# A change to a kernel

A Trainium2 kernel in raw Bass. Each change is traced through the code before it is run; then its result is given, and at the end why.

## The inputs

The reference program's inputs, by name, type and shape:

~~~text
x: float32 [6250, 256]
src: int32 [106250]
dst: int32 [106250]
edge_attr_64: float32 [106250, 64]
L0_gnn_W: float32 [256, 256]
L0_gnn_A: float32 [1, 576]
L1_gnn_W_in: float32 [256, 256]
L1_gnn_b_in: float32 [256]
L1_gnn_W_agg: float32 [3, 256, 256]
L1_gnn_W_self: float32 [3, 256, 256]
L1_gnn_b_hid: float32 [3, 256]
L1_gnn_W_out: float32 [256, 256]
L1_gnn_b_out: float32 [256]
L2_gnn_W_f: float32 [128, 256]
L2_gnn_W_b: float32 [128, 256]
L2_gnn_bias_param: float32 [256]
L3_gnn_W: float32 [256, 256]
~~~

## The kernel

This version passes the check below. Parts that the changes do not touch are left out, as marked.

~~~python
import concourse.bass as bass
from concourse import mybir
from contextlib import ExitStack
FP32 = mybir.dt.float32
I32 = mybir.dt.int32
BF16 = mybir.dt.bfloat16
ALU = mybir.AluOpType
ACT = mybir.ActivationFunctionType
AX = mybir.AxisListType
P = 128
N_NODES = 6250
N_EDGES = 106250
F = 256
E_DIM = 64
NT = -(-N_NODES // P)
NPAD = NT * P
LAST = N_NODES - (NT - 1) * P
J = 8
GE = P * J
NG = -(-N_EDGES // GE)
# ... lines 21 to 24 left out
BIG = 2.0 ** 126
# ... lines 26 to 29 left out
ALPHA = 0.2
def copy(eng, out, in_):
    return eng.tensor_scalar(out, in_, 1.0, None, ALU.mult)
# ... lines 33 to 36 left out
class Chain:
    def __init__(self, eng, sem, base=0):
        self.eng, self.sem, self.base, self.n = eng, sem, base, 0
    def __call__(self, ins):
        self.n += 1
        ins.then_inc(self.sem, 1)
        self.eng.wait_ge(self.sem, self.base + self.n)
class Kernel:
# ... lines 45 to 47 left out
        sb, dram = self.sb, self.dram
# ... lines 49 to 55 left out
        self.bounds = sb("bounds", [1, 2, 2, NG], I32)
        self.ident = sb("ident", [P, P], FP32)
        self.ones = sb("ones", [P, P], FP32)
        self.before = sb("before", [P, P], FP32)
        self.col = sb("col", [P, P], FP32)
        self.node_id = sb("node_id", [P, NT], FP32)
        self.tile_no = sb("tile_no", [P, NT], FP32)
        self.neg_base = sb("neg_base", [P, NT], FP32)
    def sb(self, name, shape, dt):
        return self.ctx.enter_context(self.nc.sbuf_tensor(name, shape, dt))
    def ps(self, name, shape, dt):
        return self.ctx.enter_context(self.nc.psum_tensor(name, shape, dt))
    def sem(self, scope, name):
        if scope not in self.scopes:
            self.scopes[scope] = handles = []
            scope.callback(self.nc.all_engine_barrier)
            scope.callback(self.nc.clear_and_free_semaphores, handles)
        self.scopes[scope].append(self.nc.alloc_semaphore(name))
        return self.scopes[scope][-1]
    def dram(self, name, shape, dt):
        return self.nc.dram_tensor(name, shape, dt, kind="Internal").ap()
    def constants(self):
        nc = self.nc
        with ExitStack() as c:
# ... lines 80 to 88 left out
            def _(pool):
                pool.memset(self.ident[:, :], 0.0).then_inc(filled, 1)
# ... lines 91 to 102 left out
            def _(dve):
                dve.wait_ge(ids_made, 3)
                dve.tensor_copy(self.col[:, :], iot[:, :]).then_inc(cast, 1)
                dve.tensor_copy(self.neg_base[:, :], iob[:, :]).then_inc(cast, 1)
# ... lines 107 to 109 left out
    def edges(self):
# ... lines 111 to 116 left out
        rec, place, logit_e = self.rec, self.place, self.logit_e
        with ExitStack() as c:
            def sb(name, shape, dt):
                return c.enter_context(nc.sbuf_tensor(name, shape, dt))
            def sem(name):
                return self.sem(c, name)
# ... lines 123 to 141 left out
            attr_free, steps, tile_steps, attr_steps = sem("attr_free"), sem("steps"), sem("tile_steps"), sem("attr_steps")
# ... lines 143 to 145 left out
            def _(sp):
# ... lines 147 to 157 left out
                sp.dma_start(self.rec_by_dst.rearrange("(g p j) c -> p g (j c)", p=P, j=J),
                             rec[:, :, :, :].rearrange("p g j c -> p g (j c)")).then_inc(stored, 16)
                sp.wait_ge(loaded, 16 * n_loads)
                sp.dma_start(self.key_row.rearrange("(g p j) -> p g j", p=P, j=J), ids[:, 1, :, :]).then_inc(stored, 16)
                with sp.Fori(0, (NG - 2) // 2) as i:
                    for q in range(2):
                        sp.wait_ge(attr_free, i * 2 + (q + 1))
                        sp.dma_start(at[:, q, :, :].rearrange("p j d -> p (j d)"),
                                     attr_full[bass.ds(i * 2 + q, 1), :, :].rearrange("g p x -> (g p) x")
# ... lines 167 to 179 left out
            def _(dve):
                dve.memset(ids[:, :, NG - 1, :], PAD_NODE).then_inc(padded, 1)
                dve.sem_inc(attr_free, 2)
                dve.wait_ge(loaded, 16 * n_loads)
                for w in range(2):
                    dve.tensor_copy(rec[:, :, :, w], ids[:, w, :, :]).then_inc(packed, 1)
                step = Chain(dve, steps)
# ... lines 187 to 191 left out
                with dve.Fori(0, NT) as b:
                    dve.tensor_scalar(is_b[:, :], tile_f[:, :], self.tile_no[:, bass.ds(b, 1)], 0.0,
                                      ALU.is_equal, ALU.add, accum_out=counts[:, bass.ds(b, 1)]).then_inc(tile_steps, 1)
# ... lines 195 to 197 left out
                step(dve.tensor_tensor_scan(upto[:, :], ones_s[:, 0:NT], total[:, :], 0.0, ALU.mult, ALU.add))
                step(dve.tensor_tensor(start[:, :], upto[:, :], total[:, :], ALU.subtract))
                step(dve.tensor_tensor(start[:, :], start[:, :], pc[:, 0, 0:NT], ALU.add))
                step(dve.tensor_scalar(start[:, :], start[:, :], 1.0, None, ALU.subtract))
                with dve.Fori(0, NT) as b:
                    tstep = Chain(dve, tile_steps, b * 4 + NT)
                    tile_no = self.tile_no[:, bass.ds(b, 1)]
                    tstep(dve.tensor_scalar(is_b[:, :], tile_f[:, :], tile_no, None, ALU.is_equal))
                    tstep(dve.tensor_tensor_scan(run[:, :], ones_s[:, :], is_b[:, :], start[:, bass.ds(b, 1)],
                                                 ALU.mult, ALU.add))
                    tstep(dve.tensor_tensor(here[:, :], is_b[:, :], run[:, :], ALU.mult))
                    tstep(dve.tensor_tensor(place_f[:, :], place_f[:, :], here[:, :], ALU.add))
                step(dve.tensor_copy(place[:, :], place_f[:, :]))
                dve.wait_ge(consts, 16)
                def logits(g, q, wait, base):
                    dve.wait_ge(attr_in[q], wait)
                    astep = Chain(dve, attr_steps, base)
                    astep(dve.tensor_tensor(prod[:, :, :], at[:, q, :, :],
                                            a_e[:, None, :].to_broadcast([P, J, E_DIM]), ALU.mult))
                    dve.sem_inc(attr_free, 1)
                    astep(dve.tensor_reduce(logit_e[:, bass.ds(g, 1), :].rearrange("p g j -> p (g j)"),
                                            prod[:, :, :], AX.X, ALU.add))
# ... lines 220 to 230 left out
    def ranges(self, order):
        nc = self.nc
        rec_dram = (self.rec_by_dst, self.rec_by_src)[order]
        with ExitStack() as c:
            def sb(name, shape, dt):
                return c.enter_context(nc.sbuf_tensor(f"{name}{order}", shape, dt))
            def sem(name):
                return self.sem(c, f"{name}{order}")
            rec = sb("rg_rec", [P, NG, J, 2], I32)
# ... lines 240 to 243 left out
            pT = c.enter_context(nc.psum_tensor(f"rg_pT{order}", [P, 2, P], FP32))
            pR = c.enter_context(nc.psum_tensor(f"rg_pR{order}", [1, 2, P], FP32))
            got, steps, turned, found = sem("rg_got"), sem("rg_steps"), sem("rg_turned"), sem("rg_found")
            block = c.enter_context(nc.Block())
            @block.sync
            def _(sp):
                sp.dma_start(rec[:, :, :, :].rearrange("p g j c -> p g (j c)"),
                             rec_dram.rearrange("(g p j) c -> p g (j c)", p=P, j=J)).then_inc(got, 16)
            @block.vector
            def _(dve):
                step = Chain(dve, steps)
                dve.wait_ge(got, 16)
                step(dve.tensor_copy(key[:, :, :], rec[:, :, :, 1 - order]))
                step(dve.tensor_reduce(ext[:, 0, :], key[:, :, :], AX.X, ALU.min))
                step(dve.tensor_reduce(ext[:, 1, :], key[:, :, :], AX.X, ALU.max))
                dve.wait_ge(turned, 1)
                step(dve.tensor_reduce(ext_t[:, 0:1], pT[0:NG, 0, :], AX.X, ALU.min))
                step(dve.tensor_reduce(ext_t[:, 1:2], pT[0:NG, 1, :], AX.X, ALU.max))
                step(dve.tensor_scalar(ext_t[:, 1:2], ext_t[:, 1:2], float(P), None, ALU.add))
                dve.wait_ge(turned, 2)
                step(dve.tensor_copy(ext_i[:, :, :], pR[:, :, 0:NG]))
                shift = P.bit_length() - 1
                dve.tensor_scalar(self.bounds[0:1, order, :, :], ext_i[:, :, :], shift, None,
# ... lines 267 to 269 left out
            def _(pe):
                pe.wait_ge(steps, 3)
                nc.tensor.transpose(pT[0:NG, 0, :], ext[:, 0, :], self.ident[:, :])
                nc.tensor.transpose(pT[0:NG, 1, :], ext[:, 1, :], self.ident[:, :]).then_inc(turned, 1)
                pe.wait_ge(steps, 6)
                nc.tensor.transpose(pR[:, 0, 0:NG], ext_t[:, 0:1], self.ident[0:NG, 0:NG])
                nc.tensor.transpose(pR[:, 1, 0:NG], ext_t[:, 1:2], self.ident[0:NG, 0:NG]).then_inc(turned, 1)
    def tiles_of_group(self, eng, order, g):
        return (eng.value_load(self.bounds[0:1, order, 0, bass.ds(g, 1)], min_val=0, max_val=NT - 1),
                eng.value_load(self.bounds[0:1, order, 1, bass.ds(g, 1)], min_val=1, max_val=NT))
    def aggregate(self, name, order, table, width, acc, at, zero, count=None):
# ... lines 281 to 283 left out
        R, GS = 4, 2
        SL, LAG = 4, 2
        tw = table.shape[1]
        with ExitStack() as c:
            def sb(nm, shape, dt):
                return c.enter_context(nc.sbuf_tensor(f"{name}_{nm}", shape, dt))
            def sem(nm):
                return self.sem(c, f"{name}_{nm}")
            rec = sb("rec", [P, R, J, 2], I32)
            rows = sb("rows", [P, GS, J, tw], BF16)
            krel = sb("krel", [P, J], FP32)
            hot = sb("hot", [P, SL * J, P], BF16)
            one = sb("one", [P, 1], BF16)
            sums = c.enter_context(nc.psum_tensor(f"{name}_sums", [P, SL * 512], FP32))
            if count is not None:
                members = c.enter_context(nc.psum_tensor(f"{name}_members", [P, SL * 512], FP32))
# ... lines 300 to 303 left out
            pool_turns = sem("pool_turns")
            hot_ready, sums_ready, steps, zeroed, added = sem("hot_ready"), sem("sums_ready"), sem("steps"), sem("zeroed"), sem("added")
# ... lines 306 to 308 left out
            def _(sp):
                with sp.Fori(0, NG // R) as i:
                    for s in range(R):
                        sp.wait_ge(rec_free, i * R + (s + 1))
                        sp.wait_ge(rec_used, i * R + (s + 1))
                        sp.dma_start(rec[:, s, :, :].rearrange("p j c -> p (j c)"),
                                     recs[bass.ds(i * R + s, 1), :, :].rearrange("g p x -> (g p) x")).then_inc(rec_in[s], 16)
            @block.gpsimd
            def _(pool):
                with pool.Fori(0, NG // R) as i:
                    for s in range(R):
# ... lines 320 to 322 left out
                        pool.sem_inc(pool_turns, 1)
                        for j in range(J):
                            pool.indirect_dma_start(
                                out=rows[:, q, j, :], out_offset=None, in_=table,
                                in_offset=bass.IndirectOffsetOnAxis(ap=rec[:, s, j, order:order + 1], axis=0),
                            ).then_inc(rows_in[q][j], 16)
            @block.vector
            def _(dve):
                dve.memset(one[:, :], 1.0).then_inc(zeroed, 1)
                dve.memset(sums[:, (SL - LAG) * 512:SL * 512], 0.0).then_inc(zeroed, 1)
                if zero:
                    dve.memset(acc[:, :, at:at + width], 0.0).then_inc(zeroed, 1)
                if count is not None:
                    dve.memset(members[:, (SL - LAG) * 512:SL * 512], 0.0).then_inc(zeroed, 1)
                    dve.memset(count[:, :], 0.0).then_inc(zeroed, 1)
                dve.wait_ge(zeroed, n_zeroed)
                dve.sem_inc(rec_free, R)
                dve.sem_inc(added, LAG)
                dve.sem_inc(hot_ready, 1)
                npair = dve.alloc_register(f"{name}_dve_pairs")
                slot = dve.alloc_register(f"{name}_dve_slot")
                old_slot = dve.alloc_register(f"{name}_dve_old_slot")
                tiles = [dve.alloc_register(f"{name}_dve_tile{k}") for k in range(LAG)]
                dve.reg_mov(npair, 0)
                dve.reg_mov(slot, 0)
                dve.reg_mov(old_slot, SL - LAG)
                for r in tiles:
                    dve.reg_mov(r, 0)
                def add_old(n, sl, b):
                    cell = acc[:, bass.ds(b, 1), at:at + width].rearrange("p a w -> p (a w)")
                    dve.wait_ge(added, n + LAG)
                    if count is not None:
                        many = count[:, bass.ds(b, 1)]
                        dve.tensor_tensor(many, many, members[:, bass.ds(sl * 512, 1)], ALU.add).then_inc(steps, 1)
                    dve.tensor_tensor(cell, cell, sums[:, bass.ds(sl * 512, width)], ALU.add).then_inc(added, 1)
                K = 2 if count is not None else 1
                with dve.Fori(0, NG // R) as i:
                    for s in range(R):
                        dve.wait_ge(rec_in[s], i * 16 + 16)
                        lo, hi = self.tiles_of_group(dve, order, i * R + s)
                        with dve.Fori(lo, hi) as b:
                            n = dve.snap(npair)
                            sl = dve.snap(slot, min_val=0, max_val=SL - 1)
                            old = dve.snap(old_slot, min_val=0, max_val=SL - 1)
                            b_old = dve.snap(tiles[0], min_val=0, max_val=NT - 1)
                            dve.wait_ge(hot_ready, n + 1)
                            dve.tensor_scalar(krel[:, :], rec[:, s, :, 1 - order], self.neg_base[:, bass.ds(b, 1)],
                                              None, ALU.add).then_inc(steps, 1)
                            dve.wait_ge(steps, n * K + 1)
                            dve.tensor_tensor(hot[:, bass.ds(sl * J, J), :], self.col[:, None, :].to_broadcast([P, J, P]),
                                              krel[:, :, None].to_broadcast([P, J, P]), ALU.is_equal).then_inc(hot_ready, 1)
                            dve.wait_ge(sums_ready, n + 1)
                            add_old(n, old, b_old)
                            for r, newer in zip(tiles, tiles[1:]):
                                dve.reg_mov(r, newer)
                            dve.reg_mov(tiles[-1], b)
                            dve.reg_add(npair, npair, 1)
                            dve.reg_alu(slot, npair, SL - 1, ALU.bitwise_and)
                            dve.reg_add(old_slot, npair, SL - LAG)
                            dve.reg_alu(old_slot, old_slot, SL - 1, ALU.bitwise_and)
                        dve.sem_inc(rec_free, 1)
                for r in tiles:
                    n = dve.snap(npair)
                    old = dve.snap(old_slot, min_val=0, max_val=SL - 1)
                    b_old = dve.snap(r, min_val=0, max_val=NT - 1)
                    dve.wait_ge(sums_ready, n + 1)
                    if count is not None:
                        dve.sem_inc(steps, 1)
                    add_old(n, old, b_old)
                    dve.reg_add(npair, npair, 1)
                    dve.reg_add(old_slot, npair, SL - LAG)
                    dve.reg_alu(old_slot, old_slot, SL - 1, ALU.bitwise_and)
                n = dve.snap(npair)
                dve.wait_ge(added, n + LAG)
                if count is not None:
                    dve.wait_ge(steps, n * K)
                dve.sem_inc(rec_free, 1)
            @block.tensor
            def _(pe):
                pe.wait_ge(zeroed, n_zeroed)
                pe.sem_inc(rows_free, GS)
                pe.sem_inc(rec_used, R)
                pe.sem_inc(sums_ready, LAG)
                npair = pe.alloc_register(f"{name}_pe_pairs")
                slot = pe.alloc_register(f"{name}_pe_slot")
                pe.reg_mov(npair, 0)
                pe.reg_mov(slot, 0)
                with pe.Fori(0, NG // R) as i:
                    for s in range(R):
                        q = s % GS
                        lo, hi = self.tiles_of_group(pe, order, i * R + s)
                        with pe.Fori(lo, hi) as b:
                            n = pe.snap(npair)
                            sl = pe.snap(slot, min_val=0, max_val=SL - 1)
                            pe.wait_ge(added, n + 1)
                            pe.wait_ge(hot_ready, n + 2)
                            out = sums[:, bass.ds(sl * 512, width)]
                            for j in range(J):
                                pe.wait_ge(rows_in[q][j], (i * (R // GS) + (s // GS + 1)) * 16)
                                hot_j = hot[:, bass.ds(sl * J + j, 1), :].rearrange("p a n -> p (a n)")
                                for part in range(3):
                                    last = nc.tensor.matmul(out, hot_j, rows[:, q, j, part * width:(part + 1) * width],
                                                            start=(j == 0 and part == 0), stop=(j == J - 1 and part == 2))
                                if count is not None:
                                    last = nc.tensor.matmul(members[:, bass.ds(sl * 512, 1)], hot_j, one[:, :],
                                                            start=(j == 0), stop=(j == J - 1))
                            last.then_inc(sums_ready, 1)
                            pe.reg_add(npair, npair, 1)
                            pe.reg_alu(slot, npair, SL - 1, ALU.bitwise_and)
                        pe.wait_ge(sums_ready, pe.snap(npair) + LAG)
                        pe.sem_inc(rows_free, 1)
                        pe.sem_inc(rec_used, 1)
    def attention(self, acc, a_dst, degree):
        nc = self.nc
        table, rec_all, place, logit_e = self.tab_z, self.rec, self.place, self.logit_e
        recs = self.rec_by_dst.rearrange("(g p j) c -> g p (j c)", p=P, j=J)
        R, GS = 4, 2
        with ExitStack() as c:
            def sb(nm, shape, dt):
                return c.enter_context(nc.sbuf_tensor(f"at_{nm}", shape, dt))
            def ps(nm, shape):
                return c.enter_context(nc.psum_tensor(f"at_{nm}", shape, FP32))
            def sem(nm):
                return self.sem(c, f"at_{nm}")
            rec = sb("rec", [P, R, J, 2], I32)
            keys = sb("keys", [P, GS, GE], I32)
            rows = sb("rows", [P, GS, J, W0], FP32)
            moved = sb("moved", [P, GS, J, 2], I32)
# ... lines 451 to 489 stand in the diff
                    for s in range(R):
                        q = s % GS
                        sp.wait_ge(rec_free, i * R + (s + 1))
                        sp.dma_start(rec[:, s, :, :].rearrange("p j c -> p (j c)"),
                                     recs[bass.ds(i * R + s, 1), :, :].rearrange("g p x -> (g p) x")).then_inc(rec_in[s], 16)
                        sp.wait_ge(keys_free, i * R + (s + 1))
                        sp.dma_start(keys[:, q, :],
                                     self.key_row.rearrange("(g e) -> g e", e=GE)[bass.ds(i * R + s, 1), :]
                                     .to_broadcast([P, GE])).then_inc(keys_in[q], 16)
            @block.gpsimd
            def _(pool):
                def scatter(g, q, reused):
                    if reused is not None:
                        pool.wait_ge(sent[q], reused)
                    pool.tensor_copy(moved[:, q, :, :], rec_all[:, bass.ds(g, 1), :, :].rearrange("p g j c -> p (g j) c")
                                     ).then_inc(copied, 1)
                    pool.tensor_copy(target[:, q, :], place[:, bass.ds(g * J, J)]).then_inc(copied, 1)
                    pool.wait_ge(copied, g * 2 + 2)
                    pool.sem_inc(pool_turns, 1)
                    for j in range(J):
                        pool.indirect_dma_start(
                            out=self.rec_by_src, in_=moved[:, q, j, :], in_offset=None,
                            out_offset=bass.IndirectOffsetOnAxis(ap=target[:, q, j:j + 1], axis=0),
                        ).then_inc(sent[q], 16)
                def gather(g, s, q, rec_at):
                    pool.wait_ge(rec_in[s], rec_at)
                    pool.wait_ge(rows_free, g + 1)
                    pool.sem_inc(pool_turns, 1)
                    for j in range(J):
                        pool.indirect_dma_start(
                            out=rows[:, q, j, :], out_offset=None, in_=table,
                            in_offset=bass.IndirectOffsetOnAxis(ap=rec[:, s, j, 0:1], axis=0),
                        ).then_inc(rows_in[q], 16)
                for s in range(R):
                    gather(s, s, s % GS, 16)
                    scatter(s, s % GS, None if s < GS else 16 * J * (s // GS))
                with pool.Fori(1, NG // R) as i:
                    for s in range(R):
                        gather(i * R + s, s, s % GS, i * 16 + 16)
                        scatter(i * R + s, s % GS, (i * (R // GS) + s // GS) * (16 * J))
                for q in range(GS):
                    pool.wait_ge(sent[q], 16 * J * (NG // GS))
            @block.vector
            def _(dve):
                dve.memset(acc[:, :, :], 0.0).then_inc(zeroed, 1)
# ... lines 535 to 545 stand in the diff
                        g = i * R + s
                        dve.wait_ge(rec_in[s], i * 16 + 16)
                        dve.wait_ge(rows_in[q], (i * (R // GS) + (s // GS + 1)) * (16 * J))
                        dve.tensor_tensor(u[:, :], rows[:, q, :, C_SRC],
# ... lines 550 to 614 stand in the diff
                        g = i * R + s
                        lo, hi = limits(pe, g)
# ... lines 617 to 639 stand in the diff
        nk = len(terms)
        with ExitStack() as c:
            def sb(nm, shape, dt):
                return c.enter_context(nc.sbuf_tensor(f"{name}_{nm}", shape, dt))
            def sem(nm):
                return self.sem(c, f"{name}_{nm}")
            xin = sb("xin", [P, 2, nk, F], FP32)
            xT = sb("xT", [P, 2, 2 * nk, P], FP32)
            weights, vecs, loads = [], [], []
            for k, (_, w) in enumerate(terms):
                if w.shape[0] == F:
                    weights.append(sb(f"w{k}", [P, 2, F], FP32))
                    loads.append((weights[k][:, :, :], w.rearrange("(c k) n -> k c n", k=P)))
                else:
                    weights.append(w)
            for k, v in enumerate(vectors):
                vecs.append(sb(f"v{k}", [P, v.shape[0]], FP32))
                loads.append((vecs[k][:, :], row_on_all(v)))
            buf = {nm: sb(nm, [P, 2] + shape, dt) for nm, shape, dt in bufs}
            pT = c.enter_context(nc.psum_tensor(f"{name}_pT", [P, 2, 4, P], FP32))
            pY = c.enter_context(nc.psum_tensor(f"{name}_pY", [P, 2, 512], FP32))
            loaded, prepared, fetched, turned, xT_ready = sem("loaded"), sem("prepared"), sem("fetched"), sem("turned"), sem("xT_ready")
            y_ready, finished, psteps, fsteps = sem("y_ready"), sem("finished"), sem("psteps"), sem("fsteps")
            stored = [sem(f"stored{s}") for s in range(2)]
            block = c.enter_context(nc.Block())
            def over_tiles(eng, body):
                body(0, 0, None)
                body(1, 1, None)
                with eng.Fori(1, NT // 2 - 1) as i:
# ... lines 669 to 673 left out
            def _(sp):
                for dst, src in loads:
                    sp.dma_start(dst, src).then_inc(loaded, 16)
                def body(t, s, used):
                    sp.wait_ge(finished, t + 1)
                    for rows, part in stores:
                        sp.dma_start(rows.rearrange("(b p) f -> b p f", p=P)[bass.ds(t, 1), :, :]
# ... lines 681 to 686 left out
            def _(dve):
                def prep(t):
# ... lines 689 to 691 left out
                    dve.sem_inc(prepared, 1)
                def body(t, s, used):
# ... lines 694 to 701 left out
                    dve.sem_inc(finished, 1)
# ... lines 703 to 708 left out
            def _(act):
# ... lines 710 to 716 left out
                def body(t, s, used):
                    act.wait_ge(turned, t + 1)
# ... lines 719 to 723 left out
            def _(pe):
                def turn(t, s):
                    pe.wait_ge(fetched, (t + 1) * nk)
                    for k in range(nk):
                        for h in range(2):
                            last = nc.tensor.transpose(pT[:, s, 2 * k + h, :], xin[:, s, k, h * P:(h + 1) * P],
                                                       self.ident[:, :])
                    last.then_inc(turned, 1)
                def body(t, s, used):
# ... lines 733 to 737 left out
                    for k in range(nk):
                        for h in range(2):
                            last = nc.tensor.matmul(pY[:, s, 0:F], xT[:, s, 2 * k + h, :], weights[k][:, h, :],
                                                    start=(k == 0 and h == 0), stop=(k == nk - 1 and h == 1))
                    last.then_inc(y_ready, 1)
# ... lines 743 to 749 left out
            def sem(nm):
                return self.sem(c, f"{name}_{nm}")
# ... lines 752 to 771 left out
    def moments(self, dve, step, t):
        step(copy(dve, self.xt[:, :], tile(self.x, t)))
        step(dve.bn_stats(self.bn[:, 0:6], self.xt[:, :]))
        dve.sem_inc(self.dve_turns, 1)
        step(dve.bn_aggr(self.bn[:, 6:8], self.bn[:, 0:6]))
        step(copy(dve, tile(self.moment, t), self.bn[:, 6:8]))
    def inverse_deviation(self, name):
        nc = self.nc
        with ExitStack() as c:
            added, rooted, inverted = (self.sem(c, f"{name}_{nm}") for nm in ("added", "rooted", "inverted"))
# ... lines 782 to 784 left out
            def _(dve):
                dve.tensor_scalar(var, var, EPS, None, ALU.add).then_inc(added, 1)
# ... lines 787 to 790 left out
            def _(act):
                act.wait_ge(added, 1)
                act.activation(var, var, ACT.Sqrt).then_inc(rooted, 1)
    def normalize(self, dve, step, t):
        x = tile(self.x, t)
        step(dve.tensor_scalar(x, x, self.moment[:, bass.ds(t, 1), 0], self.moment[:, bass.ds(t, 1), 1],
                               ALU.subtract, ALU.mult))
    def split(self, dve, step, parts, v, width):
        r = self.rest[:, 0:width]
        step(copy(dve, parts[0], v))
        step(dve.tensor_tensor(r, v, parts[0], ALU.subtract))
        step(dve.tensor_copy(parts[1], r))
        step(dve.tensor_tensor(parts[2], r, parts[1], ALU.subtract))
    def load_nodes(self):
        nc = self.nc
        x, w_z, w_f, w_b = (self.ins[n] for n in ("x", "L0_gnn_W", "L2_gnn_W_f", "L2_gnn_W_b"))
        with ExitStack() as c:
            wr = c.enter_context(nc.sbuf_tensor("ln_w", [P, 4, F], FP32))
            pw = c.enter_context(nc.psum_tensor("ln_pw", [P, 4, 2, P], FP32))
            cleared, nodes_in, w_in, turned, kept = (self.sem(c, f"ln_{n}")
                                                     for n in ("cleared", "nodes_in", "w_in", "turned", "kept"))
# ... lines 812 to 822 left out
            def _(dve):
                dve.memset(self.x[:, NT - 1, :], 0.0).then_inc(cleared, 1)
                dve.wait_ge(turned, 1)
# ... lines 826 to 830 left out
            def _(pe):
                pe.wait_ge(w_in, 48)
                for m in range(4):
                    for h in range(2):
                        last = nc.tensor.transpose(pw[:, m, h, :], wr[:, m, h * P:(h + 1) * P], self.ident[:, :])
                last.then_inc(turned, 1)
    def degree_factors(self):
        nc = self.nc
        with ExitStack() as c:
            steps, rooted = (self.sem(c, f"df_{n}") for n in ("steps", "rooted"))
# ... lines 841 to 844 left out
            def _(dve):
                step = Chain(dve, steps)
                step(dve.tensor_scalar(self.r_in[:, :], self.deg_src[:, :], 1.0, None, ALU.add))
                step(dve.tensor_scalar(self.r_out[:, :], self.deg_dst[:, :], 1.0, None, ALU.add))
# ... lines 849 to 854 left out
                step(dve.tensor_tensor(self.r_dst[:, :], safe[:, :], some[:, :], ALU.mult))
# ... lines 856 to 858 left out
            def _(act):
                act.wait_ge(steps, 4)
                for a in (self.r_in, self.r_out, safe):
                    act.activation(a[:, :], a[:, :], ACT.Sqrt).then_inc(rooted, 1)
    def finish_nodes(self):
        nc = self.nc
        CH = 7
        with ExitStack() as c:
            steps, stored = (self.sem(c, f"fn_{n}") for n in ("steps", "stored"))
            block = c.enter_context(nc.Block())
            @block.vector
            def _(dve):
                with dve.Fori(0, NT) as t:
                    step = Chain(dve, steps, t)
                    self.normalize(dve, step, t)
            @block.sync
            def _(sp):
                for b in range(0, NT - CH, CH):
                    sp.wait_ge(steps, b + CH)
# ... lines 878 to 880 left out
                sp.wait_ge(steps, NT)
# ... lines 882 to 885 left out
def tile(a, t):
    return a[:, bass.ds(t, 1), :].rearrange("p b f -> p (b f)")
def build(nc, ins, out):
    with ExitStack() as ctx:
        k = Kernel(nc, ctx, ins, out)
        sb = k.sb
        k.x = sb("x", [P, NT, F], FP32)
        k.acc = acc = sb("acc", [P, NT, F + 1], FP32)
        k.moment = sb("moment", [P, NT, 2], FP32)
        k.bn = sb("bn", [P, 8], FP32)
        k.dve_turns = ctx.enter_context(nc.semaphore("dve_turns"))
# ... lines 897 to 909 left out
        with ExitStack() as c:
            def scoped(name, shape, dt):
                return c.enter_context(nc.sbuf_tensor(name, shape, dt))
            k.rec = scoped("rec_all", [P, NG, J, 2], I32)
            k.place = scoped("place", [P, S], I32)
            k.logit_e = scoped("logit_e", [P, NG, J], FP32)
            a_dst = scoped("a_dst", [P, NT], FP32)
            k.edges()
            k.ranges(0)
            def finish_z(dve, step, t, y, buf, vec):
# ... lines 920 to 922 left out
                step(dve.tensor_tensor(k.tmp[:, :], z, vec[0][:, :], ALU.mult))
                step(dve.tensor_reduce(buf["row"][:, C_SRC:C_SRC + 1], k.tmp[:, :], AX.X, ALU.add))
                step(dve.tensor_tensor(k.tmp[:, :], z, vec[1][:, :], ALU.mult))
                step(dve.tensor_reduce(a_dst[:, bass.ds(t, 1)], k.tmp[:, :], AX.X, ALU.add))
            k.product("z", [(k.x, k.w_z)], [ins["L0_gnn_A"][0, 0:F], ins["L0_gnn_A"][0, F:2 * F]], finish_z, 6,
                      bufs=[("row", [W0], FP32)], stores=[(k.tab_z, lambda b, s: b["row"][:, s, :])])
            k.attention(acc, a_dst, k.deg_dst)
        k.ranges(1)
        def softmax_setup(dve, step):
            step(dve.tensor_scalar(acc[:, :, F], acc[:, :, F], 2.0 ** -100, None, ALU.max))
            step(dve.reciprocal(acc[:, :, F], acc[:, :, F]))
        def add_attention(dve, step, t, vec):
            x = tile(k.x, t)
            step(dve.scalar_tensor_tensor(x, tile(acc, t)[:, 0:F], acc[:, bass.ds(t, 1), F], x, ALU.mult, ALU.add))
        k.statistics("s0", add_attention, 1, softmax_setup)
        with ExitStack() as c:
# ... lines 939 to 944 left out
            def finish_in(dve, step, t, y, buf, vec):
                step(dve.tensor_tensor(tile(h, t), y, vec[0][:, :], ALU.add))
# ... lines 947 to 949 left out
            def mean(dve, step, t):
                a = tile(acc, t)[:, 0:F]
                step(dve.tensor_scalar(a, a, k.mean_src[:, bass.ds(t, 1)], None, ALU.mult))
            def finish_layer(dve, step, t, y, buf, vec):
                step(dve.tensor_tensor(k.tmp[:, :], y, vec[0][:, :], ALU.add))
                step(dve.tensor_scalar(tile(h, t), k.tmp[:, :], 0.0, None, ALU.max))
                k.split(dve, step, three(buf["parts"]), tile(h, t), F)
            for layer in range(3):
                k.aggregate(f"h{layer}", 1, k.tab_h[layer], F, acc, 0, True, count=k.deg_src if layer == 0 else None)
                if layer == 0:
                    k.degree_factors()
                k.product(f"l{layer}", [(acc, ins["L1_gnn_W_agg"][layer]), (h, ins["L1_gnn_W_self"][layer])],
# ... lines 962 to 964 left out
            def finish_out(dve, step, t, y, buf, vec):
                x = tile(k.x, t)
                step(dve.tensor_tensor(k.tmp[:, :], y, vec[0][:, :], ALU.add))
                step(dve.tensor_tensor(x, x, k.tmp[:, :], ALU.add))
# ... lines 969 to 971 left out
        def finish_fb(dve, step, t, y, buf, vec):
            for w, r in enumerate((k.r_out, k.r_in)):
                a = tile(acc, t)[:, w * H:(w + 1) * H]
                step(dve.tensor_scalar(a, y[:, w * H:(w + 1) * H], r[:, bass.ds(t, 1)], None, ALU.mult))
# ... lines 976 to 980 left out
        k.aggregate("f", 1, k.tab_fb[0], H, acc, 0, False)
        k.aggregate("b", 0, k.tab_fb[1], H, acc, H, False)
        def add_fb(dve, step, t, vec):
            x = tile(k.x, t)
            for w, r in enumerate((k.r_in, k.r_out)):
                cols = slice(w * H, (w + 1) * H)
# ... lines 987 to 1020 left out
~~~

## The check

Each version is built for the chip and then run in the instruction-level simulator with its race detector on. The run must end, and the outputs must be finite and agree with the reference within bounds. A version can fail by a data race, a semaphore race, a deadlock, NaN or inf, wrong values, a read of memory that it has not written, or a refusal by the build. The simulator fills memory that was never written with NaN and refuses most reads of bytes that still belong to an earlier tile. The race detector takes semaphore waits and drains, with what follows from them, as order. Queue order serves between TensorE's matmuls and transposes, except in the row-tile case below; on another engine it does not order a compute instruction's write after an earlier compute instruction's read, whatever the distance. It also counts as data races, when nothing orders them, two engines on one PSUM bank and 32-partition quadrant, reads included; two matmuls from different row tiles of one tiling mode into one bank and quadrant; and two Pool instructions in which different Q7 cores both read or both write the same 16 partitions, the cores being counted from each operand's start partition. A wait on an engine's compute instruction covers its earlier compute instructions. Most reads of SBUF or PSUM bytes last written under another tensor's name are refused, padding included.

## Change 1, to the kernel above

~~~diff
--- before.py
+++ after.py
@@ -451,39 +451,39 @@
             target = sb("target", [P, GS, J], I32)
             u = sb("u", [P, J], FP32)
             pen = sb("pen", [P, J, P], FP32)
-            enters = sb("enters", [P, J, P], FP32)
-            junk = sb("junk", [P, J, P], FP32)
-            hot_w = sb("hot_w", [P, J, P], FP32)
+            logit = sb("logit", [P, J, P], FP32)
+            leaky = sb("leaky", [P, J, P], FP32)
+            w = sb("w", [P, J, P], FP32)
+            w_e = sb("w_e", [P, J, P], FP32)
+            enters = sb("enters", [P, J, P], BF16)
             umax = sb("umax", [P, NT], FP32)
             mrun = sb("mrun", [P, NT], FP32)
             tmax = sb("tmax", [P, 1], FP32)
             lin = sb("lin", [P, 1], FP32)
-            adm = sb("adm", [P, 2], FP32)
+            mnew = sb("mnew", [P, 1], FP32)
+            mneg = sb("mneg", [P, 1], FP32)
             fell = sb("fell", [P, 1], FP32)
             keep = sb("keep", [P, 1], FP32)
+            keep_old = sb("keep_old", [P, 1], FP32)
+            wsum = sb("wsum", [P, 1], FP32)
             joined = sb("joined", [P, 1], FP32)
-            lg = sb("lg", [P, J], FP32)
-            lr = sb("lr", [P, J], FP32)
-            w = sb("w", [P, J], FP32)
-            krel = sb("krel", [P, J], FP32)
             u_on_nodes = ps("u_on_nodes", [P, J, P])
-            looked = ps("looked", [P, J, 64])
-            sums = ps("sums", [P, 512])
+            w_turned = ps("w_turned", [P, J, P])
+            sums = ps("sums", [P, 2 * 512])
             rec_in = [sem(f"rec_in{s}") for s in range(R)]
             rows_in = [sem(f"rows_in{s}") for s in range(GS)]
             keys_in = [sem(f"keys_in{s}") for s in range(GS)]
             sent = [sem(f"sent{s}") for s in range(GS)]
             rec_free, rows_free, keys_free = sem("rec_free"), sem("rows_free"), sem("keys_free")
             copied, zeroed, steps, u_ready, ub_ready = sem("copied"), sem("zeroed"), sem("steps"), sem("u_ready"), sem("ub_ready")
-            pen_ready, enters_ready, adm_ready, looked_up = sem("pen_ready"), sem("enters_ready"), sem("adm_ready"), sem("looked_up")
-            fell_ready, keep_ready, arg_ready, w_ready = sem("fell_ready"), sem("keep_ready"), sem("arg_ready"), sem("w_ready")
-            hot_ready, sums_ready = sem("hot_ready"), sem("sums_ready")
-            pool_turns, pe_turns, act_turns = sem("pool_turns"), sem("pe_turns"), sem("act_turns")
+            pen_ready, logit_ready, m_ready, fell_ready = sem("pen_ready"), sem("logit_ready"), sem("m_ready"), sem("fell_ready")
+            leaky_ready, w_ready, keep_ready, counted = sem("leaky_ready"), sem("w_ready"), sem("keep_ready"), sem("counted")
+            turned, w_e_ready, sums_ready, added = sem("turned"), sem("w_e_ready"), sem("sums_ready"), sem("added")
+            pool_turns, dve_turns = sem("pool_turns"), sem("dve_turns")
             block = c.enter_context(nc.Block())
-            K = 15
+            K = 7
             def limits(eng, g):
-                return (eng.value_load(self.bounds[0:1, 0, 0, bass.ds(g, 1)], min_val=0, max_val=NT - 1),
-                        eng.value_load(self.bounds[0:1, 0, 1, bass.ds(g, 1)], min_val=1, max_val=NT))
+                return self.tiles_of_group(eng, 0, g)
             @block.sync
             def _(sp):
                 with sp.Fori(0, NG // R) as i:
@@ -535,11 +535,22 @@
                 dve.memset(umax[:, :], -BIG).then_inc(zeroed, 1)
                 dve.memset(mrun[:, :], -BIG).then_inc(zeroed, 1)
                 dve.memset(degree[:, :], 0.0).then_inc(zeroed, 1)
-                dve.wait_ge(zeroed, 4)
+                dve.memset(sums[:, 512:1024], 0.0).then_inc(zeroed, 1)
+                dve.memset(keep_old[:, :], 1.0).then_inc(zeroed, 1)
+                dve.wait_ge(zeroed, 6)
                 dve.sem_inc(rec_free, R)
                 dve.sem_inc(keys_free, GS)
+                dve.sem_inc(added, 1)
                 npair = dve.alloc_register("at_dve_pairs")
+                slot = dve.alloc_register("at_dve_slot")
+                last_b = dve.alloc_register("at_dve_tile")
                 dve.reg_mov(npair, 0)
+                dve.reg_mov(slot, 0)
+                dve.reg_mov(last_b, 0)
+                def add_last(sl, b):
+                    cell = acc[:, bass.ds(b, 1), 0:F].rearrange("p a w -> p (a w)")
+                    return dve.scalar_tensor_tensor(cell, cell, keep_old[:, :], sums[:, bass.ds((1 - sl) * 512, F)],
+                                                    ALU.mult, ALU.add)
                 with dve.Fori(0, NG // R) as i:
                     for s in range(R):
                         q = s % GS
@@ -550,65 +561,90 @@
                                           logit_e[:, bass.ds(g, 1), :].rearrange("p g j -> p (g j)"), ALU.add).then_inc(u_ready, 1)
                         dve.wait_ge(u_ready, g + 1)
                         dve.wait_ge(keys_in[q], (i * (R // GS) + (s // GS + 1)) * 16)
-                        dve.wait_ge(ub_ready, g + 1)
                         lo, hi = limits(dve, g)
                         with dve.Fori(lo, hi) as b:
                             n = dve.snap(npair)
+                            sl = dve.snap(slot, min_val=0, max_val=1)
+                            b_last = dve.snap(last_b, min_val=0, max_val=NT - 1)
                             step = Chain(dve, steps, n * K)
                             at_b = bass.ds(b, 1)
+                            dve.wait_ge(counted, n + 1)
+                            dve.wait_ge(logit_ready, n + 1)
                             dve.tensor_scalar(pen[:, :, :], keys[:, q, :].rearrange("p (e j) -> p j e", j=J),
                                               self.node_id[:, at_b], -BIG, ALU.not_equal, ALU.mult).then_inc(pen_ready, 1)
                             dve.wait_ge(pen_ready, n + 1)
-                            step(dve.tensor_tensor(junk[:, :, :], u_on_nodes[:, :, :], pen[:, :, :], ALU.add))
-                            step(dve.tensor_reduce(tmax[:, :], junk[:, :, :], AX.XY, ALU.max))
+                            dve.wait_ge(ub_ready, g + 1)
+                            dve.wait_ge(leaky_ready, n + 1)
+                            dve.sem_inc(dve_turns, 1)
+                            dve.tensor_tensor_reduce(out=logit[:, :, :], in0=u_on_nodes[:, :, :], in1=pen[:, :, :], scale=1.0,
+                                                     scalar=-BIG, op0=ALU.add, op1=ALU.max,
+                                                     accum_out=tmax[:, :]).then_inc(logit_ready, 1)
+                            dve.wait_ge(logit_ready, n + 2)
                             step(dve.tensor_tensor(umax[:, at_b], umax[:, at_b], tmax[:, :], ALU.max))
-                            step(copy(dve, adm[:, 0:1], a_dst[:, at_b]))
                             step(dve.tensor_tensor(lin[:, :], umax[:, at_b], a_dst[:, at_b], ALU.add))
-                            step(dve.scalar_tensor_tensor(adm[:, 1:2], lin[:, :], ALPHA, lin[:, :], ALU.mult, ALU.max))
-                            step(dve.tensor_tensor(fell[:, :], mrun[:, at_b], adm[:, 1:2], ALU.subtract))
-                            step(copy(dve, mrun[:, at_b], adm[:, 1:2]))
-                            step(dve.tensor_scalar(krel[:, :], rec[:, s, :, 1], self.neg_base[:, at_b], None, ALU.add))
-                            dve.wait_ge(looked_up, n + 1)
-                            step(dve.tensor_tensor(lg[:, :], u[:, :], looked[:, :, 0], ALU.add))
-                            step(dve.scalar_tensor_tensor(lr[:, :], lg[:, :], ALPHA, lg[:, :], ALU.mult, ALU.max))
-                            step(dve.tensor_tensor(lr[:, :], lr[:, :], looked[:, :, 1], ALU.subtract))
-                            step(dve.tensor_scalar(lr[:, :], lr[:, :], 0.0, None, ALU.min))
-                            dve.wait_ge(w_ready, n + 1)
-                            for j in range(J):
-                                last = dve.tensor_scalar(hot_w[:, j, :], self.col[:, :], krel[:, j:j + 1], w[:, j:j + 1],
-                                                         ALU.is_equal, ALU.mult)
-                            last.then_inc(hot_ready, 1)
-                            dve.wait_ge(enters_ready, n + 1)
+                            step(dve.scalar_tensor_tensor(mnew[:, :], lin[:, :], ALPHA, lin[:, :], ALU.mult, ALU.max))
+                            dve.tensor_scalar(mneg[:, :], mnew[:, :], -1.0, None, ALU.mult).then_inc(m_ready, 1)
+                            dve.tensor_tensor(fell[:, :], mrun[:, at_b], mnew[:, :], ALU.subtract).then_inc(fell_ready, 1)
+                            dve.wait_ge(fell_ready, n + 1)
+                            step(copy(dve, mrun[:, at_b], mnew[:, :]))
+                            dve.wait_ge(sums_ready, n + 1)
+                            add_last(sl, b_last).then_inc(added, 1)
+                            for half in range(2):
+                                dve.wait_ge(turned, n * 2 + half + 1)
+                                js = slice(half * J // 2, (half + 1) * J // 2)
+                                dve.tensor_copy(w_e[:, js, :], w_turned[:, js, :]).then_inc(w_e_ready, 1)
+                            dve.wait_ge(keep_ready, n + 1)
+                            den = acc[:, at_b, F:F + 1].rearrange("p a w -> p (a w)")
+                            step(dve.scalar_tensor_tensor(den, den, keep[:, :], wsum[:, :], ALU.mult, ALU.add))
+                            dve.wait_ge(added, n + 2)
+                            step(dve.tensor_scalar(keep_old[:, :], keep[:, :], 1.0, None, ALU.mult))
+                            dve.wait_ge(counted, n + 2)
                             step(dve.tensor_tensor(degree[:, at_b], degree[:, at_b], joined[:, :], ALU.add))
-                            dve.wait_ge(keep_ready, n + 1)
-                            dve.wait_ge(sums_ready, n + 1)
-                            cell = acc[:, at_b, :].rearrange("p a w -> p (a w)")
-                            step(dve.scalar_tensor_tensor(cell, cell, keep[:, :], sums[:, 0:F + 1], ALU.mult, ALU.add))
                             assert step.n == K
+                            dve.reg_mov(last_b, b)
                             dve.reg_add(npair, npair, 1)
+                            dve.reg_sub(slot, 1, slot)
                         dve.sem_inc(rec_free, 1)
                         dve.sem_inc(keys_free, 1)
+                n = dve.snap(npair)
+                sl = dve.snap(slot, min_val=0, max_val=1)
+                b_last = dve.snap(last_b, min_val=0, max_val=NT - 1)
+                dve.wait_ge(sums_ready, n + 1)
+                add_last(sl, b_last).then_inc(added, 1)
+                dve.wait_ge(added, n + 2)
+                dve.sem_inc(dve_turns, 1)
             @block.scalar
             def _(act):
+                act.sem_inc(leaky_ready, 1)
+                act.sem_inc(counted, 1)
                 npair = act.alloc_register("at_act_pairs")
                 act.reg_mov(npair, 0)
                 with act.Fori(0, NG) as g:
                     lo, hi = limits(act, g)
                     with act.Fori(lo, hi) as b:
                         n = act.snap(npair)
+                        act.wait_ge(logit_ready, n + 2)
+                        act.activation(leaky[:, :, :], logit[:, :, :], ACT.Prelu, bias=a_dst[:, bass.ds(b, 1)], scale=1.0,
+                                       alpha=ALPHA).then_inc(leaky_ready, 1)
+                        act.wait_ge(leaky_ready, n + 2)
+                        act.wait_ge(m_ready, n + 1)
+                        act.activation(w[:, :, :], leaky[:, :, :], ACT.Exp, bias=mneg[:, :], scale=1.0,
+                                       accum_out=wsum[:, :]).then_inc(w_ready, 1)
+                        act.wait_ge(fell_ready, n + 1)
+                        act.activation(keep[:, :], fell[:, :], ACT.Exp).then_inc(keep_ready, 1)
                         act.wait_ge(pen_ready, n + 1)
                         act.activation(enters[:, :, :], pen[:, :, :], ACT.Identity, bias=1.0, scale=1.0 / BIG,
-                                       accum_out=joined[:, :]).then_inc(enters_ready, 1)
-                        act.wait_ge(steps, n * K + 7)
-                        act.activation(keep[:, :], fell[:, :], ACT.Exp).then_inc(keep_ready, 1)
-                        act.wait_ge(steps, n * K + 13)
-                        act.activation(w[:, :], lr[:, :], ACT.Exp).then_inc(w_ready, 1)
+                                       accum_out=joined[:, :]).then_inc(counted, 1)
                         act.reg_add(npair, npair, 1)
             @block.tensor
             def _(pe):
+                pe.wait_ge(zeroed, 6)
                 pe.sem_inc(rows_free, GS)
+                pe.sem_inc(sums_ready, 1)
                 npair = pe.alloc_register("at_pe_pairs")
+                slot = pe.alloc_register("at_pe_slot")
                 pe.reg_mov(npair, 0)
+                pe.reg_mov(slot, 0)
                 with pe.Fori(0, NG // R) as i:
                     for s in range(R):
                         q = s % GS
@@ -617,23 +653,26 @@
                         pe.wait_ge(rows_in[q], (i * (R // GS) + (s // GS + 1)) * (16 * J))
                         pe.wait_ge(u_ready, g + 1)
                         for j in range(J):
-                            last = nc.tensor.matmul(u_on_nodes[:, j, :], u[:, j:j + 1].to_broadcast([P, P]),
-                                                    self.ident[:, :], start=True, stop=True)
+                            last = nc.tensor.transpose(u_on_nodes[:, j, :], u[:, j:j + 1].to_broadcast([P, P]), self.ident[:, :])
                         last.then_inc(ub_ready, 1)
                         with pe.Fori(lo, hi) as b:
                             n = pe.snap(npair)
-                            pe.wait_ge(enters_ready, n + 1)
-                            pe.wait_ge(steps, n * K + 6)
+                            sl = pe.snap(slot, min_val=0, max_val=1)
+                            pe.wait_ge(w_ready, n + 1)
                             for j in range(J):
-                                last = nc.tensor.matmul(looked[:, j, 0:2], enters[:, j, :], adm[:, :], start=True, stop=True)
-                            last.then_inc(looked_up, 1)
-                            pe.wait_ge(hot_ready, n + 1)
+                                last = nc.tensor.transpose(w_turned[:, j, :], w[:, j, :], self.ident[:, :])
+                                if j % (J // 2) == J // 2 - 1:
+                                    last.then_inc(turned, 1)
+                            pe.wait_ge(added, n + 1)
                             for j in range(J):
-                                last = nc.tensor.matmul(sums[:, 0:F + 1], hot_w[:, j, :], rows[:, q, j, 0:F + 1],
+                                if j % (J // 2) == 0:
+                                    pe.wait_ge(w_e_ready, n * 2 + (j // (J // 2) + 1))
+                                last = nc.tensor.matmul(sums[:, bass.ds(sl * 512, F)], w_e[:, j, :], rows[:, q, j, 0:F],
                                                         start=(j == 0), stop=(j == J - 1))
                             last.then_inc(sums_ready, 1)
                             pe.reg_add(npair, npair, 1)
-                        pe.wait_ge(sums_ready, pe.snap(npair))
+                            pe.reg_sub(slot, 1, slot)
+                        pe.wait_ge(sums_ready, pe.snap(npair) + 1)
                         pe.sem_inc(rows_free, 1)
     def product(self, name, terms, vectors, finish, finish_steps, prepare=None, prepare_steps=0, bufs=(), stores=()):
         nc = self.nc
~~~

### Trace

1. Diff by hunk.
 - Hunk 1, buffers: `junk`, `hot_w`, `adm`, `lg`, `lr`, `krel` and `looked` go. `logit`, `leaky`, `w`, `w_e` ([P, J, P] FP32), `enters` (now BF16), `mnew`, `mneg`, `keep_old`, `wsum` and `w_turned` (PSUM) come. `sums` grows to two banks.
 - Hunk 1, semaphores: new are `logit_ready`, `m_ready`, `leaky_ready`, `counted`, `turned`, `w_e_ready`, `added` and `dve_turns`. `K` goes from 15 to 7.
 - Hunk 2: two more memsets (`sums[:, 512:1024]` and `keep_old`), which make six on `zeroed`, a credit of 1 on `added`, registers `slot` and `last_b`, and the helper `add_last`.
 - Hunk 3, DVE: the pair body is rewritten with a delayed accumulate and a tail after the loops.
 - Hunk 3, ACT: credits on `leaky_ready` and `counted`, then Prelu, Exp, Exp and Identity per pair.
 - Hunk 3 and 4, PE: `zeroed` wait, credit on `sums_ready`, transposes for `u_on_nodes` and `w_turned`, and alternating `sums` banks.

2. Space. The five [P, J, P] FP32 tiles take 4096 bytes each, and `enters` takes 2048: 22528 bytes against 16384 for the old four. The growth is about 6 KiB. The SBUF total cannot be formed, since several allocations are left out. In PSUM, `u_on_nodes` is 8*128*4 = 4096 bytes, two banks; `w_turned` takes two; `sums` takes 1024*4 bytes, two. Six of eight banks are used here.

3. Are the new operands legal? `tensor_tensor_reduce` reads `u_on_nodes` in PSUM and `pen` in SBUF, which is one PSUM tensor input, the most that the Trainium skill's page on PSUM allows a VectorE instruction. `add_last` reads `cell` in SBUF and `sums` in PSUM, again one. PE reads only SBUF (`w`, `w_e`, `rows`, `u`) and writes FP32. The `sums` output is 256 FP32 columns from column 0 or 512, inside one 2 KiB bank. Pool gains nothing. The BF16 `enters` lies in SBUF and its accumulator `joined` is FP32. Nothing in these operands calls for a refusal.

4. Does `K = 7` agree with the steps? Chain calls per pair: umax (1), lin (2), mnew (3), copy to mrun (4), den (5), keep_old (6), degree (7). `assert step.n == K` holds, and the base `n * K` gives 0, 7, 14 for n = 0, 1, 2.

5. DVE entry. The memsets are acc, umax, mrun, degree, `sums[:, 512:1024]` and keep_old, each with `.then_inc(zeroed, 1)`. Six increments meet `dve.wait_ge(zeroed, 6)`. The credits then issued are `rec_free` +4, `keys_free` +2 and `added` +1. PE passes its own `zeroed` wait and issues `rows_free` +2 and `sums_ready` +1. ACT issues `leaky_ready` +1 and `counted` +1.

6. Group 0. SP sees `rec_free` 4 and `keys_free` 2 and loads slots 0 and 1. Pool sees `rec_in[0]` 16 and `rows_free` 2, and gathers, giving `rows_in[0]` = 128. DVE computes `u`, `u_ready` = 1. PE waits for 1, transposes eight times into `u_on_nodes`, and sets `ub_ready` = 1. `u` is written before PE reads it, and the transposes are the first writes of those banks in `attention`. This part proceeds with no unordered pair.

7. Pair n = 0 on DVE, in issue order. `dve.wait_ge(counted, n + 1)` needs 1: the ACT credit gives 1. Next comes `dve.wait_ge(logit_ready, n + 1)`, which needs 1. Who raises `logit_ready` before this point? The increments of that name must be listed. The only one printed is the `.then_inc(logit_ready, 1)` on `dve.tensor_tensor_reduce`, which stands after this wait on the same engine.

8. Might a start credit stand elsewhere? The DVE prologue is whole: memset of acc, then the lines of hunk 2, whose `sem_inc` targets are rec_free, keys_free and added. The ACT block is whole in hunk 3: leaky_ready and counted. The PE block credits rows_free and sums_ready. SP and Pool in `attention` are printed in full and never name `logit_ready`. Its semaphore is a local of this function, so a left-out line in another function cannot reach it. The printed ranges (490 to 534, 546 to 549, 615 to 616) join up with the diff ranges without a gap.

9. Was a credit intended? The later waits read `dve.wait_ge(logit_ready, n + 2)` on DVE after the reduce and `act.wait_ge(logit_ready, n + 2)` on ACT. With one increment per pair and no credit, the value after pair 0 would be 1, so those waits for 2 would also never be met. The numbering assumes a start value of 1 that no line supplies. An accumulator output does not alter this, as the code attaches a single increment of 1, and the first wait stands before the instruction in any case.

10. Does the pair loop run at all? `tiles_of_group` gives lo ≤ NT - 1 and hi ≥ 1, with hi derived from the group's maximum key plus P and a shift by 7, and lo from its minimum. Thus hi is at least lo + 1, and group 0 enters the loop with n = 0.

11. State at the stop. DVE waits for `logit_ready` ≥ 1 at value 0. ACT waits for `logit_ready` ≥ 2. PE waits for `w_ready` ≥ 1, which ACT would raise. SP stops once its two keys slots and four rec slots are spent, and Pool stops at `rows_free` ≥ 3. No queue can move DVE on.

12. Remaining handshakes, briefly. `sums_ready` needs n + 1 with a credit of 1, so DVE at n = 0 reads `sums[:, 512:768]`, the zeroed bank, while PE writes bank 0 after `added` ≥ 1. At n = 1, PE needs `added` 2, so the read of bank 1 is done. The tail wait `sums_ready` ≥ n + 1 fits too. `turned` and `w_e_ready` rise by 2 per pair, and their waits match. `leaky_ready` n + 1 guards the rewrite of `logit` against the earlier Prelu read. `counted` n + 1 guards `pen` against the Identity read. These balances make `logit_ready` the odd one out.

13. Weighing. The missing credit is met in the very first pair on every schedule. No race, NaN or wrong value can appear before it, since the new arithmetic past the first pair is never reached. A build refusal over an unseen space total is possible but has no support in the printed lines. The forecast is that the run stops with DVE waiting on `logit_ready`: a deadlock.

Verdict before the run: it deadlocks (chance of passing: 3 in 100).

### Result

The version deadlocked.

~~~text
DeadlockException: Deadlock detected!
simulate(): machine quiescent with 21 timeline(s) still parked — deadlock:
  Core 0: DVE waits for an instruction of its own.
  The program has branches, so an instruction said to be still to come may never run.
  Core 0: DVE is stuck at I-14249 (FusedRegOps, just before kernel.py:573): at_logit_ready (Sem120) is 0 and must be >= 1. DVE I-15148 (ISA, kernel.py:579) would add 1, but comes 5 instructions after this wait, on the same engine; 3 more instructions would add to
~~~

## Trying a fix

Step 7 found this: DVE's I-14249 needs `at_logit_ready` (Sem120) at 1 and reads 0, with I-15148, the reduce, behind it. A start credit of 1 must come from DVE's prologue, which also serves the `n + 2` waits; the message is cut after "would add to".

~~~diff
--- before.py
+++ after.py
@@ -542,4 +542,5 @@
                 dve.sem_inc(keys_free, GS)
                 dve.sem_inc(added, 1)
+                dve.sem_inc(logit_ready, 1)
                 npair = dve.alloc_register("at_dve_pairs")
                 slot = dve.alloc_register("at_dve_slot")
~~~

The count now starts at 1, so pair n finds n + 1 before the reduce and n + 2 after it on DVE and ACT alike. The patch takes no space. Everything past the first wait runs for the first time: a node without any incoming edge would get weights exp(0) = 1, which harms only if such a node counts, and a hidden race is possible. The recounted handshakes on `pen`, `leaky`, `w`, `w_e` and `sums` close, so a pass is likely. Chance of passing: 85 in 100.

The patched version stopped with an error in the simulator.

~~~text
NotImplementedError: the simulator doesn't model ACTIVATE function Prelu
~~~

### A second try, on top of the first

The first fault is gone: with the credit on `logit_ready` the pair loop runs, and a second fault that the deadlock hid now shows. The message says that the simulator does not model the ACTIVATE function Prelu. The only printed use is the `act.activation` that writes `leaky`, brought in by change 1; the kernel before it took leaky values with `scalar_tensor_tensor` on DVE. Until the credit was there, ACT stood at `logit_ready` n + 2, just in front of it. The repair has to give max(ALPHA * x, x) for x = `logit` + `a_dst` in operations already used here. Two DVE instructions do so. The first is one more step, so `K` is 8. The second raises `leaky_ready`, whose start credit therefore moves to DVE, and ACT keeps its wait for n + 2 before the Exp.

~~~diff
--- before.py
+++ after.py
@@ -482,5 +482,5 @@
             pool_turns, dve_turns = sem("pool_turns"), sem("dve_turns")
             block = c.enter_context(nc.Block())
-            K = 7
+            K = 8
             def limits(eng, g):
                 return self.tiles_of_group(eng, 0, g)
@@ -543,4 +543,5 @@
                 dve.sem_inc(added, 1)
                 dve.sem_inc(logit_ready, 1)
+                dve.sem_inc(leaky_ready, 1)
                 npair = dve.alloc_register("at_dve_pairs")
                 slot = dve.alloc_register("at_dve_slot")
@@ -582,4 +583,8 @@
                                                      accum_out=tmax[:, :]).then_inc(logit_ready, 1)
                             dve.wait_ge(logit_ready, n + 2)
+                            step(dve.tensor_scalar(logit[:, :, :], logit[:, :, :], a_dst[:, at_b], None, ALU.add))
+                            flat = logit[:, :, :].rearrange("p j n -> p (j n)")
+                            dve.scalar_tensor_tensor(leaky[:, :, :].rearrange("p j n -> p (j n)"), flat, ALPHA, flat,
+                                                     ALU.mult, ALU.max).then_inc(leaky_ready, 1)
                             step(dve.tensor_tensor(umax[:, at_b], umax[:, at_b], tmax[:, :], ALU.max))
                             step(dve.tensor_tensor(lin[:, :], umax[:, at_b], a_dst[:, at_b], ALU.add))
@@ -617,5 +622,4 @@
             @block.scalar
             def _(act):
-                act.sem_inc(leaky_ready, 1)
                 act.sem_inc(counted, 1)
                 npair = act.alloc_register("at_act_pairs")
@@ -625,7 +629,4 @@
                     with act.Fori(lo, hi) as b:
                         n = act.snap(npair)
-                        act.wait_ge(logit_ready, n + 2)
-                        act.activation(leaky[:, :, :], logit[:, :, :], ACT.Prelu, bias=a_dst[:, bass.ds(b, 1)], scale=1.0,
-                                       alpha=ALPHA).then_inc(leaky_ready, 1)
                         act.wait_ge(leaky_ready, n + 2)
                         act.wait_ge(m_ready, n + 1)
~~~

Prelu no longer appears. Eight steps match `K = 8`. `leaky_ready` still goes from n + 1 to n + 2 in pair n; DVE's wait before the next reduce orders the `logit` rewrite, and `keep_ready` n + 1 puts the Exp's read before the next write of `leaky`. No space is added. The Exp with a per-partition bias and accumulator, the transposes and the delayed sums may still show a fault, and a node without edges could get a nonzero sum. A pass is likelier than not. Chance of passing: 80 in 100.

The patched version passed the check.

The pass confirms both patches: the credit on `logit_ready` and the leaky values on DVE. The first cures the deadlock. The first try says that this credit must come from DVE's prologue; that is too strict, since another engine's prologue could have given it, as ACT's gives the credit on `counted`. The second computes the same function in modelled operations and gives up a part of the change, ACT's activation for `leaky`. The feared nonzero sum for a node without edges did not fail this check, which proves it harmless only for these inputs. The patched version was not run on a chip.

## Why change 1 failed

Two faults stood in change 1, one behind the other. The rule for the first is that a wait whose only increment stands behind it on the same engine is never met. It follows from the code and the message. The old pair body had no wait for an earlier pair's reduce: it ordered `junk` and `tmax` by its own `steps` chain, and its other per-pair counts started at 0 with waits for n + 1.

The credit is a cure: in pair 0 there is no earlier reduce to wait for, and in later pairs the wait still demands the previous one. A chip would be harmed by the deadlock too: the Trainium skill's page on debugging hangs lists unsatisfiable semaphore waits as a cause.

The rule for the second comes from its message: a version that executes a function that the simulator does not model cannot pass this check, however well its waits balance. The old `attention` was protected by using Exp and Identity alone on ACT. This stop shows a limit of the simulator and no fault of a chip.

The trace in hindsight. The verdict was right. Steps 7 to 9 decided it.

Step 11 is false in "two keys slots and four rec slots are spent". SP loads rec slots 0, 1 and 2, then needs `keys_free` at 3 while it holds 2, so three rec slots are spent.

The reason in step 13 is true but too weak for what it concludes: the arithmetic of the first pair is not reached either. Step 3 looked at operands and their places, but not at whether the simulator models each activation function.

Step 10 rests partly on left-out lines of `ranges`; the message settles that the loop was entered. The space doubt of steps 2 and 13 is settled too, as the program was built. The handshakes of step 12 ran in the patched version and held, except that `leaky_ready` there guards `logit` against a DVE read in place of the Prelu read.

To carry over. When a change makes a loop wait on a semaphore before the instruction of the same trip that raises it, list every increment of that semaphore and check that a line not held up by that wait, such as one in some engine's prologue, supplies the count for the first trip. Then check each newly used function behind that wait, since a deadlock hides whatever comes after it.
